# Early loads of dispatched rows into the first expert-tile buffer during the drain of the attention pipeline on the sync queue, with the matching tile semaphore count

A Trainium2 kernel in raw Bass, reviewed for correctness before it was run.

## The reference

~~~python
import numpy as np
import jax
import jax.numpy as jnp
def _softmax(x, axis=-1):
    return jax.nn.softmax(x, axis=axis)
def _gelu(x):
    return jax.nn.gelu(x, approximate=True)
def _silu(x):
    return jax.nn.silu(x)
def _sigmoid(x):
    return jax.nn.sigmoid(x)
def _layernorm(x, axis=-1, eps=1e-05):
    m = jnp.mean(x, axis=axis, keepdims=True)
    v = jnp.var(x, axis=axis, keepdims=True)
    return (x - m) / jnp.sqrt(v + eps)
def _scatter_add(tgt, idx, src, axis=0):
    return tgt.at[idx].add(src)
def _segment_sum(src, seg, n):
    return jax.ops.segment_sum(src, seg, n)
kernel_name = 'mk_seq_preln_d1_jaxref_r8_f6f91c'
def setup_inputs(seed: int=0):
    np.random.seed(seed)
    _w = jnp.asarray
    def _L0_attn_setup():
        import jax, jax.numpy as jnp
        import numpy as np
        NUM_HEAD = 16
        D_Q = 64
        D_KV = 64
        ROPE_BASE = 10000.0
        def _cos_sin(seq_len, dim):
            pos = jnp.arange(seq_len, dtype=jnp.float32)[:, None]
            ids = jnp.arange(dim // 2, dtype=jnp.float32)
            theta = ROPE_BASE ** (-2.0 * ids) / (dim // 2)
            r = pos * theta[None, :]
            return (jnp.cos(r), jnp.sin(r))
        def _rope(x, cos, sin):
            b, s, d = x.shape
            xv = x.reshape(b, s, d // 2, 2)
            x0, x1 = (xv[..., 0], xv[..., 1])
            out = jnp.stack([x0 * cos - x1 * sin, x1 * cos + x0 * sin], axis=-1)
            return out.reshape(b, s, d)
        key = jax.random.key(seed)
        ks = jax.random.split(key, 10)
        d_model, d_q, d_kv = (128, D_Q, D_KV)
        b, s = (2, 256)
        w = lambda k, i, o: jax.random.normal(k, (i, o), dtype=jnp.float32) * 0.02
        return {'x': jax.random.normal(ks[0], (b, s, d_model), dtype=jnp.float32), 'Wd_q_w': w(ks[1], d_model, d_q), 'Wd_q_b': jnp.zeros((d_q,), jnp.float32), 'Wu_q_w': w(ks[2], d_q, d_model), 'Wu_q_b': jnp.zeros((d_model,), jnp.float32), 'Wq_r_w': w(ks[3], d_q, d_model), 'Wq_r_b': jnp.zeros((d_model,), jnp.float32), 'Wk_r_w': w(ks[4], d_model, d_model), 'Wk_r_b': jnp.zeros((d_model,), jnp.float32), 'Wd_kv_w': w(ks[5], d_model, d_kv), 'Wd_kv_b': jnp.zeros((d_kv,), jnp.float32), 'Wu_k_w': w(ks[6], d_kv, d_model), 'Wu_k_b': jnp.zeros((d_model,), jnp.float32), 'Wu_v_w': w(ks[7], d_kv, d_model), 'Wu_v_b': jnp.zeros((d_model,), jnp.float32), 'Wo_w': w(ks[8], d_model, d_model), 'Wo_b': jnp.zeros((d_model,), jnp.float32)}
    _L0_attn_in = _L0_attn_setup()
    def _L0_ffn_setup():
        import jax, jax.numpy as jnp
        import numpy as np
        B, S, D_MODEL, D_FF, N_EXPERTS, TOP_K = (4, 128, 128, 512, 24, 2)
        key = jax.random.key(seed)
        ks = jax.random.split(key, 7)
        sd = 1.0 / np.sqrt(D_MODEL)
        sf = 1.0 / np.sqrt(D_FF)
        return {'x': jax.random.normal(ks[0], (B, S, D_MODEL), jnp.float32), 'gate_w': jax.random.uniform(ks[1], (D_MODEL, N_EXPERTS), jnp.float32, -sd, sd), 'gate_b': jax.random.uniform(ks[2], (N_EXPERTS,), jnp.float32, -sd, sd), 'w1': jax.random.uniform(ks[3], (N_EXPERTS, D_MODEL, D_FF), jnp.float32, -sd, sd), 'b1': jax.random.uniform(ks[4], (N_EXPERTS, D_FF), jnp.float32, -sd, sd), 'w2': jax.random.uniform(ks[5], (N_EXPERTS, D_FF, D_MODEL), jnp.float32, -sf, sf), 'b2': jax.random.uniform(ks[6], (N_EXPERTS, D_MODEL), jnp.float32, -sf, sf)}
    _L0_ffn_in = _L0_ffn_setup()
    _d = {'L0_attn_x': _L0_attn_in['x'], 'L0_attn_Wd_q_w': _L0_attn_in['Wd_q_w'], 'L0_attn_Wd_q_b': _L0_attn_in['Wd_q_b'], 'L0_attn_Wu_q_w': _L0_attn_in['Wu_q_w'], 'L0_attn_Wu_q_b': _L0_attn_in['Wu_q_b'], 'L0_attn_Wq_r_w': _L0_attn_in['Wq_r_w'], 'L0_attn_Wq_r_b': _L0_attn_in['Wq_r_b'], 'L0_attn_Wk_r_w': _L0_attn_in['Wk_r_w'], 'L0_attn_Wk_r_b': _L0_attn_in['Wk_r_b'], 'L0_attn_Wd_kv_w': _L0_attn_in['Wd_kv_w'], 'L0_attn_Wd_kv_b': _L0_attn_in['Wd_kv_b'], 'L0_attn_Wu_k_w': _L0_attn_in['Wu_k_w'], 'L0_attn_Wu_k_b': _L0_attn_in['Wu_k_b'], 'L0_attn_Wu_v_w': _L0_attn_in['Wu_v_w'], 'L0_attn_Wu_v_b': _L0_attn_in['Wu_v_b'], 'L0_attn_Wo_w': _L0_attn_in['Wo_w'], 'L0_attn_Wo_b': _L0_attn_in['Wo_b'], 'L0_ffn_gate_w': _L0_ffn_in['gate_w'], 'L0_ffn_gate_b': _L0_ffn_in['gate_b'], 'L0_ffn_w1': _L0_ffn_in['w1'], 'L0_ffn_b1': _L0_ffn_in['b1'], 'L0_ffn_w2': _L0_ffn_in['w2'], 'L0_ffn_b2': _L0_ffn_in['b2']}
    _x0 = _d['L0_attn_x']
    _d['L0_attn_x'] = jax.random.normal(jax.random.fold_in(jax.random.key(seed), 1), (16, 256, 128), dtype=_x0.dtype)
    del _x0
    return _d
def reference(L0_attn_x, L0_attn_Wd_q_w, L0_attn_Wd_q_b, L0_attn_Wu_q_w, L0_attn_Wu_q_b, L0_attn_Wq_r_w, L0_attn_Wq_r_b, L0_attn_Wk_r_w, L0_attn_Wk_r_b, L0_attn_Wd_kv_w, L0_attn_Wd_kv_b, L0_attn_Wu_k_w, L0_attn_Wu_k_b, L0_attn_Wu_v_w, L0_attn_Wu_v_b, L0_attn_Wo_w, L0_attn_Wo_b, L0_ffn_gate_w, L0_ffn_gate_b, L0_ffn_w1, L0_ffn_b1, L0_ffn_w2, L0_ffn_b2):
    def _L0_attn_ref(x, Wd_q_w, Wd_q_b, Wu_q_w, Wu_q_b, Wq_r_w, Wq_r_b, Wk_r_w, Wk_r_b, Wd_kv_w, Wd_kv_b, Wu_k_w, Wu_k_b, Wu_v_w, Wu_v_b, Wo_w, Wo_b):
        import jax, jax.numpy as jnp
        import numpy as np
        NUM_HEAD = 16
        D_Q = 64
        D_KV = 64
        ROPE_BASE = 10000.0
        def _cos_sin(seq_len, dim):
            pos = jnp.arange(seq_len, dtype=jnp.float32)[:, None]
            ids = jnp.arange(dim // 2, dtype=jnp.float32)
            theta = ROPE_BASE ** (-2.0 * ids) / (dim // 2)
            r = pos * theta[None, :]
            return (jnp.cos(r), jnp.sin(r))
        def _rope(x, cos, sin):
            b, s, d = x.shape
            xv = x.reshape(b, s, d // 2, 2)
            x0, x1 = (xv[..., 0], xv[..., 1])
            out = jnp.stack([x0 * cos - x1 * sin, x1 * cos + x0 * sin], axis=-1)
            return out.reshape(b, s, d)
        b, s, d_model = x.shape
        h = NUM_HEAD
        hd = d_model // h
        scale = jnp.sqrt(jnp.float32(h + D_KV + D_Q))
        def heads(t):
            return t.reshape(b, s, h, hd).transpose(0, 2, 1, 3)
        cos, sin = _cos_sin(s, d_model)
        ct_q = x @ Wd_q_w + Wd_q_b
        qt_c = heads(ct_q @ Wu_q_w + Wu_q_b)
        qt_r = heads(_rope(ct_q @ Wq_r_w + Wq_r_b, cos, sin))
        query = qt_c + qt_r
        ct_kv = x @ Wd_kv_w + Wd_kv_b
        kt_c = heads(ct_kv @ Wu_k_w + Wu_k_b)
        kt_r = heads(_rope(x @ Wk_r_w + Wk_r_b, cos, sin))
        key = kt_c + kt_r
        value = heads(ct_kv @ Wu_v_w + Wu_v_b)
        attn = jnp.einsum('bhqd,bhkd->bhqk', query, key) / scale
        attn = jax.nn.softmax(attn, axis=-1)
        out = jnp.einsum('bhqk,bhkd->bhqd', attn, value)
        out = out.transpose(0, 2, 1, 3).reshape(b, s, d_model)
        return out @ Wo_w + Wo_b
    def _L0_ffn_ref(x, gate_w, gate_b, w1, b1, w2, b2):
        import jax, jax.numpy as jnp
        import numpy as np
        B, S, D_MODEL, D_FF, N_EXPERTS, TOP_K = (4, 128, 128, 512, 24, 2)
        b, s, d = x.shape
        xt = x.reshape(-1, d)
        t = xt.shape[0]
        scores = xt @ gate_w + gate_b
        topv, topi = jax.lax.top_k(scores, TOP_K)
        gates = jax.nn.softmax(topv, axis=-1)
        cw = jnp.zeros((t, N_EXPERTS), x.dtype).at[jnp.arange(t)[:, None], topi].add(gates)
        out = jnp.zeros_like(xt)
        for e in range(N_EXPERTS):
            h = jax.nn.gelu(xt @ w1[e] + b1[e], approximate=False)
            y = h @ w2[e] + b2[e]
            out = out + cw[:, e:e + 1] * y
        return out.reshape(b, s, d)
    x = L0_attn_x
    x = x + _L0_attn_ref(_layernorm(x, axis=-1), L0_attn_Wd_q_w, L0_attn_Wd_q_b, L0_attn_Wu_q_w, L0_attn_Wu_q_b, L0_attn_Wq_r_w, L0_attn_Wq_r_b, L0_attn_Wk_r_w, L0_attn_Wk_r_b, L0_attn_Wd_kv_w, L0_attn_Wd_kv_b, L0_attn_Wu_k_w, L0_attn_Wu_k_b, L0_attn_Wu_v_w, L0_attn_Wu_v_b, L0_attn_Wo_w, L0_attn_Wo_b)
    x = x + _L0_ffn_ref(_layernorm(x, axis=-1), L0_ffn_gate_w, L0_ffn_gate_b, L0_ffn_w1, L0_ffn_b1, L0_ffn_w2, L0_ffn_b2)
    return x
_drawn_inputs = setup_inputs
def setup_inputs(seed=0):
    import zlib
    import numpy as np
    out = dict(_drawn_inputs(seed))
    spreads = {'L0_attn_Wd_q_b': (0.0, 0.8),
     'L0_attn_Wu_q_b': (0.0, 0.8),
     'L0_attn_Wq_r_b': (0.0, 0.8),
     'L0_attn_Wk_r_b': (0.0, 0.8),
     'L0_attn_Wd_kv_b': (0.0, 0.768),
     'L0_attn_Wu_k_b': (0.0, 0.8),
     'L0_attn_Wu_v_b': (0.0, 0.1),
     'L0_attn_Wo_b': (0.0, 0.1)}
    factors = {'L0_attn_Wd_q_w': 8.0,
     'L0_attn_Wu_q_w': 8.0,
     'L0_attn_Wq_r_w': 8.0,
     'L0_attn_Wk_r_w': 8.0,
     'L0_attn_Wd_kv_w': 8.0,
     'L0_attn_Wu_k_w': 8.0,
     'L0_attn_Wu_v_w': 6.039,
     'L0_ffn_b1': 4.377,
     'L0_ffn_b2': 3.14}
    for name, (base, spread) in spreads.items():
        noise = np.random.default_rng([zlib.crc32(name.encode()), seed]).standard_normal(out[name].shape)
        drawn = base * np.exp(spread * noise) if base else spread * noise
        out[name] = jnp.asarray(drawn.astype(out[name].dtype))
    for name, factor in factors.items():
        out[name] = (out[name] * factor).astype(out[name].dtype)
    return out
~~~

## The kernel before

This version passed the check below.

Parts that the change does not touch are left out, as marked.

~~~python
from contextlib import ExitStack
import numpy as np
import concourse.bass as bass
from concourse import mybir
F32 = mybir.dt.float32
BF16 = mybir.dt.bfloat16
U32 = mybir.dt.uint32
I32 = mybir.dt.int32
ALU = mybir.AluOpType
ACT = mybir.ActivationFunctionType
AX = mybir.AxisListType
P = 128
NB, S, D = 16, 256, 128
H, HD = 16, 8
DQ = 64
NE, DF, TOPK = 24, 512, 2
FC = DF // P
QT = S // P
T = NB * S
NT = T // P
NG = 4
NQ = H // NG
NP = 3
VW = 32
KR = NP * NP * HD
SCALE = float(H + 2 * DQ) ** -0.5
EPS = 1e-5
REG = T + P
ROWW = D + 4
TILES = (TOPK * T + NE * (P - 1)) // P
UNROLL, SLOTS = 8, 8
TILES = -(-TILES // UNROLL) * UNROLL
CHUNK = 4
PADR = 16
PADDED, PLAN = 4, 17
C_ID, C_TRI, C_ONE = 0, P, 2 * P
C_COS = 3 * P
C_SIN = C_COS + 2 * S
C_EXP = C_SIN + 2 * S
C_BASE = C_EXP + NE
C_PART = C_BASE + NE
C_PAD = C_PART + 1
C_OWN = C_PAD + 1
C_STEP = C_OWN + 2 * NE
NCONST = C_STEP + 2
W_D = 0
W_U = W_D + P
W_KR = W_U + 5 * P
W_O = W_KR + 2 * P
W_G = W_O + P
W_B1 = W_G + NE
W_B = W_B1 + NE * FC
NW = W_B + 8
R_O, R_G = 0, P
NR = R_G + NE
# ... lines 56 to 59 left out
def shape_constants():
# ... lines 61 to 75 left out
    c[:, C_EXP:C_EXP + NE] = np.arange(NE)
    c[:, C_BASE:C_BASE + NE] = np.arange(NE) * REG
    c[:, C_PART] = p
    c[:, C_PAD] = TOPK * T
    for i in range(2):
        n = i * P + p
        own, left = n * PADR // P, n - NE * P // PADR
        c[:, C_OWN + i * NE:C_OWN + (i + 1) * NE] = ROWW * (own[:, None] == np.arange(NE))
        c[:, C_STEP + i] = ROWW * np.where(left < 0, n * PADR % P, NE * REG + PADR * left)
    return c
def result_rows():
    p, t, k = np.ogrid[0:P, 0:NT, 0:TOPK]
    return (TOPK * (P * t + p) + k).astype(np.uint32).reshape(P, NT * TOPK)
def build(nc, x_in, w_in, r_in, b2_in, w1_in, w2_in, c_in, rows_in, out):
    with ExitStack() as ctx:
        def sb(name, shape, dt=F32):
            return ctx.enter_context(nc.sbuf_tensor(name, shape, dt))
        def ps(name, shape):
            return ctx.enter_context(nc.psum_tensor(name, shape, F32))
        def sem(name):
            return ctx.enter_context(nc.semaphore(name))
        dispatched = nc.dram_tensor("dispatched", ((NE + 1) * REG, ROWW), F32, kind="Internal").ap()
        weighed_out = nc.dram_tensor("weighed_out", (2, P, S), F32, kind="Internal").ap()
        inverse_out = nc.dram_tensor("inverse_out", (H, S), F32, kind="Internal").ap()
        parts_out = nc.dram_tensor("parts_out", (2, NP, D * S), BF16, kind="Internal").ap()
        results = nc.dram_tensor("results", (TOPK * T, D), F32, kind="Internal").ap()
# ... lines 102 to 157 left out
        count = sb("count", [P, 3, NE])
        counti = sb("counti", [P, NE], I32)
        past = sb("past", [P, 2, NE])
        place_ = sb("place_", [P, 4])
# ... lines 162 to 168 left out
        gtmp = sb("gtmp", [P, 2, NT])
        tin = [sb(f"tin{i}", [P, ROWW]) for i in range(SLOTS)]
        ridx = [sb(f"ridx{i}", [P, 1], U32) for i in range(SLOTS)]
        tT = [turn1[:, 0:P], turn2[:, 0:P]]
# ... lines 173 to 186 left out
        def own_columns(i, first, n):
            v = vm[i][:, :, :, :]
            return bass.AP(tensor=v.tensor, offset=v.offset + first,
                           ap=[v.ap[0], [2 * VW, QT * H // 2], [VW + VW // 2, 2], [1, n]])
        ident = consts[:, C_ID:C_ID + P]
        mturn = pm[0:NP * NG, 0:S]
        IN_USE = 2 * H * S // DF
        SPREAD = 16 * (NP + 1)
        HALF = H // 2
# ... lines 196 to 222 left out
        gate_st, gexp_done = sem("gate_st"), sem("gexp_done")
        tile_in = [sem(f"tile_in{i}") for i in range(SLOTS)]
        tile_out = [sem(f"tile_out{i}") for i in range(SLOTS)]
        tT_full, tT_done, ridx_done, w1_done = sem("tT_full"), sem("tT_done"), sem("ridx_done"), sem("w1_done")
# ... lines 227 to 234 left out
        def known_count(eng, value):
            return value if isinstance(value, int) else eng.compute_val(value)
        def wait_apart(eng, s, value):
            if isinstance(value, int):
# ... lines 239 to 263 left out
        class Tile:
            def __init__(self, turn, k, ahead):
                self.n = turn * UNROLL + (k + ahead)
                self.round, self.slot = turn * (UNROLL // SLOTS) + (k + ahead) // SLOTS, (k + ahead) % SLOTS
                self.pair = self.slot % 2
                self.real = not isinstance(self.n, int) or 0 <= self.n < TILES
        def expert_of(eng, tile):
            return eng.value_load(table[0:1, 0, bass.ds(tile.n, 1)], min_val=0, max_val=NE - 1)
        class Held:
            def __init__(self, b):
# ... lines 274 to 276 left out
        def leading(b, s, q):
            return (b, s, q + 3) if q < 1 else (b + 1, 1 - s, q - 1)
        def turning(b, s, q):
            return (b, s, q + 2) if q < 2 else (b + 1, 1 - s, q - 2)
        def leads(held, q):
            return held.attend if q < 1 else held.lead
        def turns(held, q):
            return held.attend if q < 2 else held.lead
        block = ctx.enter_context(nc.Block())
        @block.sync
        def _(sp):
# ... lines 288 to 293 left out
            sp.dma_start(brow[:, :], r_in.partition_broadcast(P)).then_inc(ld_r, 16)
            sp.dma_start(x_all[:, 2 * QT:NT, :], xv[:, 2 * QT:NT, :]).then_inc(ld_x, 16)
            sp.dma_start(rows[:, :, :], rows_in.rearrange("p (t k) -> p t k", t=NT)).then_inc(ld_x, 16)
            w1v = w1_in.rearrange("p (e f) -> p e f", e=NE)
            w2v = w2_in.rearrange("p (e c d) -> p e c d", e=NE, c=FC)
            def store_parts(m):
                done, read = known_count(sp, m + 1), known_count(sp, m * SPREAD)
                wait(sp, part3_done, done)
                for half in range(2):
                    wait(sp, spread_in[half], read)
                sp.dma_start(parts_out.rearrange("z i (p s) -> p (z i) s", s=S),
                             qkp[:, :, :, :].rearrange("p z i s -> p (z i) s")).then_inc(stored_parts, 16)
            def spread_rows(m, s, half):
                stores, scored = known_count(sp, (m + 1) * 16), known_count(sp, (m - 2) * H + (half + 1) * HALF)
                wait(sp, stored_parts, stores)
                wait(sp, s2_full, scored)
                q, k = parts_out[0], parts_out[1]
                w = NP * HD
                hs = slice(half * HALF, (half + 1) * HALF)
                fs = slice(half * HALF * S, (half + 1) * HALF * S)
                sp.dma_start(krows[s][0:KR, hs, :],
                             k.rearrange("i (d f) -> (i d) f", d=HD)[:, None, fs].broadcast_to([NP * HD, NP, HALF * S])
                             ).then_inc(spread_in[half], 16)
                for i in range(NP):
                    sp.dma_start(qrows[s][w * i:w * (i + 1), hs, :],
                                 q.rearrange("i (d f) -> d i f", d=HD)[:, :, fs]).then_inc(spread_in[half], 16)
            def add_maxima(m, s, j):
                turned = known_count(sp, m * NQ + (j + 1))
                wait(sp, mt_done, turned)
                sp.dma_start(qrows[s][KR:KR + NP, NG * j:NG * j + NG, :], mrow[j % 2][:, :]).then_inc(max_in[j], 16)
            def store_weighed(b):
                done, read = known_count(sp, b + 1), known_count(sp, b * 16)
                wait(sp, pv_done, done)
                wait(sp, nums_in, read)
                wait(sp, few_in, read)
                sp.dma_start(weighed_out.rearrange("r p s -> p r s"), weighed_sb[:, :, :]).then_inc(weighed_st, 16)
            def weighed_rows():
                return weighed_out.rearrange("r (c i x) s -> (r c i) (x s)", c=NG, i=2)
            def load_few(b):
                stores, stored_inv = known_count(sp, (b + 1) * 16), known_count(sp, b * 16)
                wait(sp, weighed_st, stores)
                wait(sp, inv_out, stored_inv)
                sp.dma_start(few[:, :], weighed_rows()[:, 0:S].rearrange("n (k w) -> n k w", k=HD)).then_inc(few_in, 16)
            def store_inverse(b):
                done, read = known_count(sp, b + 1), known_count(sp, b * 16)
                wait(sp, inv_st, done)
                wait(sp, sums_in, read)
                sp.dma_start(inverse_out.rearrange("n (k w) -> n k w", k=HD), few[:, :]).then_inc(inv_out, 16)
            def load_weighed(b):
                stores, used = known_count(sp, (b + 1) * 16), known_count(sp, b)
                wait(sp, weighed_st, stores)
                wait(sp, wo_full, used)
                sp.dma_start(outT[:, :], weighed_rows()[:, S:(HD + 1) * S]).then_inc(nums_in, 16)
                wait(sp, inv_out, stores)
                wait(sp, norm_st, used)
                sp.dma_start(sums[:, :], inverse_out[:, None, :].broadcast_to([H, HD, S])).then_inc(sums_in, 16)
            def step(b, s):
                held = Held(b)
                known = isinstance(b, int)
                if held.lead and not (known and b == 0):
                    spread_rows(b + 1, 1 - s, 1)
                if held.weigh:
                    store_weighed(b - 1)
                if held.attend:
                    add_maxima(*turning(b, s, 0))
                if held.weigh:
                    load_few(b - 1)
                if held.project and not (known and b < 2):
                    e = (b - 2) * (NE // (NB - 4))
                    sp.dma_start(w1[:, bass.ds(e, NE // (NB - 4)), 0:DF], w1v[:, bass.ds(e, NE // (NB - 4)), :]).then_inc(ld_w1, 16)
                if known and b < 2:
                    e = slice(b * NE // 2, (b + 1) * NE // 2)
                    sp.dma_start(w1[:, e, DF:DF + D], b2_in.partition_broadcast(P).rearrange("p (e d) -> p e d", e=NE)[:, e, :]
                                 ).then_inc(ld_b2, 16)
                if known and NB - 4 <= b < NB:
                    n = (NE - IN_USE) // 4
                    e = IN_USE + n * (b - (NB - 4))
                    sp.dma_start(w2[:, e:e + n, :, :], w2v[:, e:e + n, :, :]).then_inc(ld_w2, 16)
                if held.attend:
                    add_maxima(*turning(b, s, 1))
                if held.weigh:
                    store_inverse(b - 1)
                if held.project:
                    store_parts(b + 2)
                if held.lead:
                    add_maxima(*turning(b, s, 2))
                if held.weigh:
                    load_weighed(b - 1)
                if known and b == NB:
                    second_weights(0, IN_USE)
                if held.project:
                    spread_rows(b + 2, s, 0)
                if held.lead:
                    add_maxima(*turning(b, s, 3))
            def second_weights(first, last):
                sp.wait_ge(s2_full, NB * H)
                for e in range(first, last, 4):
                    sp.dma_start(w2[:, e:e + 4, :, :], w2v[:, e:e + 4, :, :]).then_inc(ld_w2, 16)
            sp.wait_ge(neg_st, 2)
            store_parts(0)
            for half in range(2):
                spread_rows(0, 0, half)
            store_parts(1)
            add_maxima(0, 0, 0)
            spread_rows(1, 1, 0)
            add_maxima(0, 0, 1)
            spread_rows(1, 1, 1)
            pipeline(sp, step)
            sp.wait_ge(table_done, 1)
            sp.wait_ge(sent, QT * TOPK * 16 * NB)
            sp.wait_ge(pads_out, 32)
            def step(turn, k):
                t = Tile(turn, k, 0)
                if not t.real:
                    return
                first = sp.value_load(table[0:1, 1, bass.ds(t.n, 1)], min_val=0, max_val=NE * REG)
                wait(sp, ridx_done, t.n - (SLOTS - 1))
                sp.dma_start(tin[t.slot][:, :], dispatched[bass.ds(first, P), :]).then_inc(tile_in[t.slot], 16)
            tile_pipeline(sp, step)
            for u in range(SLOTS):
                sp.wait_ge(tile_out[u], 16 * (TILES // SLOTS))
            sp.wait_ge(w1_done, TILES)
            rv = results.rearrange("(t p k) d -> p t (k d)", p=P, k=TOPK)
            for c in range(NT // CHUNK):
                sp.dma_start(chunk(c).rearrange("p t k d -> p t (k d)"), rv[:, c * CHUNK:(c + 1) * CHUNK, :]).then_inc(back[c], 16)
            ov = out.rearrange("p (t d) -> p t d", t=NT)
            for c in range(NT // CHUNK):
                sp.wait_ge(final[c % 2], c // 2 + 1)
                sp.dma_start(ov[:, c * CHUNK:(c + 1) * CHUNK, :], x_all[:, c * CHUNK:(c + 1) * CHUNK, :]).then_inc(stored, 16)
            sp.wait_ge(stored, 16 * (NT // CHUNK))
        @block.tensor
        def _(pe):
            def pass1(m, s, h):
                if h % HALF == 0:
                    wait(pe, spread_in[h // HALF], (m + 1) * SPREAD)
                wait(pe, max_done, m * H + (h - 1))
                for t in range(QT):
                    mm = nc.tensor.matmul(s1[h % 2][:, t, :], qrows[s][0:KR, h, t * P:(t + 1) * P],
                                          krows[s][0:KR, h, :], start=True, stop=True)
                mm.then_inc(s1_full, 1)
            def turn_max(m, s, j):
                wait(pe, split_done, m * NQ + (j + 1))
                wait(pe, mt_done, m * NQ + j)
                for t in range(QT):
                    mm = nc.tensor.matmul(mturn[:, t * P:(t + 1) * P], mxp[j % 2][:, t, :, :].rearrange("p i g -> p (i g)"),
                                          ident16[:, :], start=True, stop=True)
                mm.then_inc(mt_full, 1)
            def pass2(b, s, h):
                if h % NG == 0:
                    wait(pe, max_in[h // NG], (b + 1) * 16)
                wait(pe, exp_done, b * H + (h - 1))
                for t in range(QT):
                    mm = nc.tensor.matmul(s2[h % 2][:, t, :], krows[s][0:KR + NP, h, t * P:(t + 1) * P],
                                          qrows[s][0:KR + NP, h, :], start=True, stop=True)
                mm.then_inc(s2_full, 1)
            def weigh(b, s, j, t):
                r, i = divmod(j, 2)
                if j == 0 and t == 0:
                    wait(pe, v_done, b + 1)
                    wait(pe, pv_done, b)
                wait(pe, exp_done, b * H + NG * (j + 1))
                for c in range(NG):
                    mm = nc.tensor.matmul(pv[VW * c:VW * (c + 1), r, :], vm[s][:, t, (r * NG + c) * 2 + i, :],
                                          pr[j % 2][:, c, t, :],
                                          start=(i == 0 and t == 0), stop=(i == 1 and t == QT - 1), skip_group_check=True)
                mm.then_inc(pv_full, 2)
            def out_bias():
                pe.wait_ge(vst_done, 2)
                nc.tensor.matmul(pb[:, 0:D], sums[:, 0:D], wts[:, W_O:W_O + P], start=True, stop=True).then_inc(obias_full, 1)
            def x_turned(b):
                wait(pe, xn_done, b + 1)
                wait(pe, vst_done, b)
                for t in range(QT):
                    mm = nc.tensor.transpose(pb[:, t * P:(t + 1) * P], xn[:, t, :], ident)
                mm.then_inc(xT_full, 1)
            def compress(b):
                wait(pe, xT_done, b + 1)
                nc.tensor.matmul(pb[:, 0:S], wts[:, W_D:W_D + P], xnT[:, :], start=True, stop=True).then_inc(ct_full, 1)
            def rotary(b, turned, full, bank):
                wq = W_U + (1 + turned) * P
                wk = W_KR + turned * P
# ... lines 475 to 503 left out
            def rank(b):
                wait(pe, chosen_done, b + 1)
                wait(pe, x2_done, min(b + 2, NB) if isinstance(b, int) else b + 2)
                w = QT * NE
                nc.tensor.matmul(pa[:, 0:w], tri16[:, :], chosen[:, :, :].rearrange("p t e -> p (t e)"),
                                 start=True, stop=False, skip_group_check=True)
                nc.tensor.matmul(pa[:, NE:w], one16[:, :], chosen[:, 0, :], start=False, stop=False, skip_group_check=True)
                nc.tensor.matmul(pa[:, w:w + NE], one16[:, :], chosen[:, 0, :], start=False, stop=False, skip_group_check=True)
                nc.tensor.matmul(pa[:, w:w + NE], one16[:, :], chosen[:, 1, :], start=False, stop=True,
                                 skip_group_check=True).then_inc(rank_full, 1)
            def step(b, s):
                held = Held(b)
                for h in range(H):
                    q, g = divmod(h, NG)
                    if leads(held, q):
                        m, ms, j = leading(b, s, q)
                        pass1(m, ms, NG * j + g)
                    if held.attend:
                        pass2(b, s, h)
                    if g == 2 and turns(held, q):
                        turn_max(*turning(b, s, q))
                    if h == 1 and held.weigh:
                        for t in range(QT):
                            weigh(b - 1, 1 - s, NQ - 1, t)
                    if q > 0 and g % 2 == 1 and held.attend:
                        weigh(b, s, q - 1, g // 2)
                    if held.project:
                        if h == 0:
                            wait(pe, r1_done, b + 3)
                            rotary(b + 2, 1, r2_full, pb)
                        elif h == 3:
                            wait(pe, r2_done, b + 3)
                            plain(b + 2, pb)
                        elif h == 6:
                            wait(pe, qk_done, b + 3)
                            values(b + 2)
                    if held.prepare:
                        if h == 8:
                            x_turned(b + 3)
                        elif h == 10:
                            compress(b + 3)
                        elif h == 13:
                            wait(pe, ct_done, b + 4)
                            rotary(b + 3, 0, r1_full, pb)
                    if held.mix:
                        if h == 4:
                            project_out(b - 2)
                        elif h == 12:
                            x2_turned(b - 2, s)
                        elif h == 14:
                            gate(b - 2)
                    if held.route and h == 8:
                        rank(b - 3)
            pe.wait_ge(ld_id, 16)
            pe.wait_ge(ld_w, 32)
            for m in range(2):
                x_turned(m)
                compress(m)
                pe.wait_ge(ct_done, m + 1)
                wait(pe, r1_done, m)
                rotary(m, 0, r1_full, lead_banks[0])
                wait(pe, r2_done, m)
                rotary(m, 1, r2_full, lead_banks[1])
                wait(pe, qk_done, m)
                plain(m, lead_banks[2])
                values(m)
            pe.wait_ge(bias_st, 5)
            out_bias()
            pe.wait_ge(obias_st, 1)
            x_turned(2)
            compress(2)
            pe.wait_ge(ct_done, 3)
            pe.wait_ge(r1_done, 2)
            rotary(2, 0, r1_full, pb)
            pe.wait_ge(set_v, 8)
            pe.wait_ge(id_done, 1)
            for h in range(NG):
                pass1(0, 0, h)
            for j in range(2):
                for g in range(NG):
                    pass1(0, 0, NG * (j + 1) + g)
                turn_max(0, 0, j)
            pe.wait_ge(qk_done, 2)
            pipeline(pe, step)
            pe.wait_ge(plan_st, PLAN)
            pe.wait_ge(rank_done, NB + 1)
            for i in range(2):
                mm = nc.tensor.transpose(pa[0:1, i * P:(i + 1) * P], place_[:, i:i + 1], ident)
            mm.then_inc(table_full, 1)
            pe.wait_ge(table_done, 1)
            pe.wait_ge(ld_w2, 16 * (4 + IN_USE // 4))
            def turn_tile(t):
                wait(pe, tile_in[t.slot], (t.round + 1) * 16)
                nc.tensor.transpose(tps[t.pair][:, 0:P], tin[t.slot][:, 0:D], ident).then_inc(tT_full, 1)
            def hidden(t):
                wait(pe, tT_done, t.n + 1)
                for c in range(FC):
                    mm = nc.tensor.matmul(hps[t.pair][:, :, :].rearrange("p a s -> p (a s)")[:, c * P:(c + 1) * P],
                                          w1s[t.slot % 4][:, c * P:(c + 1) * P], tT[t.pair], start=True, stop=True)
                mm.then_inc(h_full, 1)
            def result(t, e):
                wait(pe, gelu_done, t.n + 1)
                wait(pe, y_done, t.n - 1)
                for c in range(FC):
                    mm = nc.tensor.matmul(yps[t.pair][:, 0, 0:D], hT[t.pair][:, c, :],
                                          w2[:, bass.ds(e, 1), c, :].rearrange("p o d -> p (o d)"), start=(c == 0), stop=(c == FC - 1))
                mm.then_inc(y_full, 1)
            def tile_step(turn, k):
                after, now, before = Tile(turn, k, 1), Tile(turn, k, 0), Tile(turn, k, -1)
                if before.real:
                    e = expert_of(pe, before)
                if after.real:
                    turn_tile(after)
                if now.real:
                    hidden(now)
                if before.real:
                    result(before, e)
            turn_tile(Tile(0, 0, 0))
            tile_pipeline(pe, tile_step)
        @block.scalar
        def _(act):
            def exponents(b, h):
                if h % NG == 0:
                    wait(act, pv_full, b * H + (h - NG))
                wait(act, s2_full, b * H + (h + 1))
                nc.scalar.activation(pr[h // NG % 2][:, h % NG, :, :], s2[h % 2][:, :, :], ACT.Exp,
                                     scale=SCALE).then_inc(exp_done, 1)
            def take_maxima(m, j):
                wait(act, mt_full, m * NQ + (j + 1))
                if j < 2:
                    wait(act, max_in[j + 2], m * 16)
                else:
                    wait(act, max_in[j - 2], (m + 1) * 16)
                nc.scalar.copy(mrow[j % 2][:, :], mturn).then_inc(mt_done, 1)
            def first_part(b):
                wait(act, qk_done, b + 1)
                wait(act, stored_parts, b * 16)
                nc.scalar.copy(qkp[:, :, 0, :], qk[:, :].rearrange("p (z s) -> p z s", z=2)).then_inc(part1_done, 1)
            def second_part(b):
                wait(act, rest_done, b + 1)
                nc.scalar.copy(qkp[:, :, 1, :], rest[:, :].rearrange("p (z s) -> p z s", z=2)).then_inc(part2_done, 1)
            def take_xT(b):
                wait(act, xT_full, b + 1)
                nc.scalar.copy(xnT[:, :], pb[:, 0:S]).then_inc(xT_done, 1)
            def take_ct(b):
                wait(act, ct_full, b + 1)
                nc.scalar.activation(ct[:, :], pb[:, 0:S], ACT.Identity, bias=wts[:, W_B:W_B + 1]).then_inc(ct_done, 1)
            def take_weighted(b):
                wait(act, pv_full, (b + 1) * H)
                wait(act, weighed_st, b * 16)
                nc.scalar.copy(weighed_sb[:, :, :], pv[:, :, :]).then_inc(pv_done, 1)
            def take_values(b):
                wait(act, v_full, b + 1)
                wait(act, v_done, b)
                nc.scalar.copy(vst[:, :, :], pb[:, 0:S].rearrange("p (t d) -> p t d", t=QT)).then_inc(vst_done, 1)
            def normalise_x(b, t):
                if isinstance(b, int) and b < 5:
                    act.wait_ge(shift1_st, 6)
                wait_apart(act, xT_full, b)
                last = nc.scalar.activation(xn[:, t, :], x_all[:, bass.ds(b * QT + t, 1), :].rearrange("p o d -> p (o d)"),
                                            ACT.Identity, bias=shift1[:, bass.ds(b * QT + t, 1)],
                                            scale=rstd1[:, bass.ds(b * QT + t, 1)])
                if t == QT - 1:
                    last.then_inc(xn_done, 1)
            def normalise_rows(b, s, t):
                if t == 0:
                    wait_apart(act, sent, (b - 1) * (QT * TOPK * 16))
                wait_apart(act, shift_st, (b + 1) * 2)
                last = nc.scalar.activation(pay[s][:, t, :, 0:D], x_all[:, bass.ds(b * QT + t, 1), :].broadcast_to([P, TOPK, D]),
                                            ACT.Identity, bias=shift2[:, t:t + 1], scale=rstd2[:, t:t + 1])
                if t == QT - 1:
                    last.then_inc(xn2_done, 1)
            def take_x2T(b):
                wait(act, x2T_full, b + 1)
                nc.scalar.copy(xn2T[:, :], pa[:, 0:S]).then_inc(x2T_done, 1)
            def step(b, s):
                held = Held(b)
                for h in range(H):
                    q, g = divmod(h, NG)
                    if g == 3 and turns(held, q):
                        m, _, j = turning(b, s, q)
                        take_maxima(m, j)
                    if held.attend:
# ... lines 687 to 727 left out
            def tile_step(turn, k):
# ... lines 729 to 733 left out
                for c in range(FC):
                    last = nc.scalar.activation(hT[t.pair][:, c, :], hps[t.pair][:, :, :].rearrange("p a s -> p (a s)")[:, c * P:(c + 1) * P],
                                                ACT.Gelu, bias=wts[:, bass.ds(e * FC + (W_B1 + c), 1)])
                last.then_inc(gelu_done, 1)
            tile_pipeline(act, tile_step)
# ... lines 739 to 747 left out
        def _(dve):
# ... lines 749 to 760 left out
            def normalise_x(b):
                dve.wait_ge(rstd1_st, 2 if b < 2 else 4)
                wait(dve, xT_full, b)
                for t in range(QT):
                    last = nc.vector.tensor_scalar(xn[:, t, :], x_all[:, bass.ds(b * QT + t, 1), :].rearrange("p o d -> p (o d)"),
                                                   mv1[:, bass.ds(b * QT + t, 1), 0:1].rearrange("p o d -> p (o d)"),
                                                   rstd1[:, bass.ds(b * QT + t, 1)], ALU.subtract, ALU.mult)
                last.then_inc(xn_done, 1)
            def take_rotary(b, full, turn, col, done, free, bank):
# ... lines 770 to 786 left out
            def take_out(b):
                wait(dve, wo_full, b + 1)
                wait(dve, xb_done, b + 1)
                xs = x_all[:, bass.ds(b * QT, QT), :]
                nc.vector.tensor_tensor(xs, pa[:, 0:S].rearrange("p (t d) -> p t d", t=QT), xs, ALU.add).then_inc(x2_done, 1)
            def row_stats(b):
                wait_apart(dve, x2_done, b + 1)
                for t in range(QT):
                    nc.vector.bn_stats(st2[:, t, :], x_all[:, bass.ds(b * QT + t, 1), :].rearrange("p o d -> p (o d)")).then_inc(ln2_st, 1)
            def row_means(b):
                wait_apart(dve, ln2_st, b * 2 * QT + QT)
                for t in range(QT):
                    nc.vector.bn_aggr(mv2[:, t, :], st2[:, t, :]).then_inc(ln2_st, 1)
            TOP = 7
# ... lines 801 to 808 left out
            def best_experts(b):
                wait_apart(dve, top_st, b * TOP + 2)
                for t in range(QT):
                    nc.vector.max_index(arg8[:, t, :], top8[:, t, :], sc[:, t, :]).then_inc(top_st, 1)
                nc.vector.tensor_copy(top_all[:, bass.ds(b * QT, QT), :], top8[:, :, 0:TOPK]).then_inc(top_st, 1)
            def expert_numbers(b):
                wait(dve, top_st, b * TOP + 5)
# ... lines 816 to 825 left out
            POS = 3
# ... lines 827 to 948 left out
            link(nc.vector.tensor_tensor(count[:, 0, :], after, consts[:, C_BASE:C_BASE + NE], ALU.subtract))
            link(nc.vector.tensor_scalar(counti[:, :], count[:, 0, :], float(P - 1), None, ALU.add))
            link(nc.vector.tensor_scalar(counti[:, :], counti[:, :], 7, None, ALU.arith_shift_right))
            link(nc.vector.tensor_copy(count[:, 1, :], counti[:, :]))
            link(nc.vector.tensor_tensor_scan(count[:, 2, :], consts[:, C_ONE:C_ONE + NE], count[:, 1, :], 0.0, ALU.mult, ALU.add))
            part = consts[:, C_PART:C_PART + 1]
# ... lines 955 to 958 left out
            link(nc.vector.tensor_tensor(place_[:, 3:4], part, place_[:, 3:4], ALU.subtract))
            link(nc.vector.tensor_scalar(place_[:, 2:3], place_[:, 2:3], float(REG), None, ALU.mult))
            link(nc.vector.scalar_tensor_tensor(place_[:, 1:2], place_[:, 3:4], float(P), place_[:, 2:3], ALU.mult, ALU.add))
            link(nc.vector.tensor_scalar(place_[:, 1:2], place_[:, 1:2], float(NE * REG), None, ALU.min))
            assert links[0] == PLAN
            dve.wait_ge(table_full, 1)
# ... lines 965 to 967 left out
            def take_tile(t):
                wait(dve, tT_full, t.n + 1)
                nc.vector.tensor_copy(tT[t.pair], tps[t.pair][:, 0:P]).then_inc(tT_done, 1)
                wait(dve, tile_out[t.slot], t.round * 16)
                nc.vector.tensor_copy(ridx[t.slot][:, :], tin[t.slot][:, D:D + 1].bitcast(U32)).then_inc(ridx_done, 1)
            def take_weights(t, e):
                wait(dve, y_done, t.n - 3)
                nc.vector.tensor_copy(w1s[t.slot % 4], w1[:, bass.ds(e, 1), :].rearrange("p o f -> p (o f)")).then_inc(w1_done, 1)
            def take_result(t):
                wait(dve, y_full, t.n + 1)
                nc.vector.tensor_tensor(yo[t.slot], yps[t.pair][:, 0, 0:D], w1s[t.slot % 4][:, DF:DF + D], ALU.add).then_inc(y_done, 1)
            def tile_step(turn, k):
                later, after, before = Tile(turn, k, 2), Tile(turn, k, 1), Tile(turn, k, -1)
# ... lines 981 to 1013 left out
        def _(pool):
# ... lines 1015 to 1049 left out
            def add_out_bias(b):
                wait_apart(pool, xn_done, b + 1)
                xs = x_all[:, bass.ds(b * QT, QT), :]
                nc.gpsimd.tensor_tensor(xs, xs, brow[:, None, R_O:R_O + D].broadcast_to([P, QT, D]), ALU.add).then_inc(xb_done, 1)
            def add_biases(b):
# ... lines 1055 to 1070 left out
            def send(b, s, t):
                if t == 0:
                    wait_apart(pool, sent, (b - 1) * (QT * TOPK * 16))
                    nc.gpsimd.tensor_copy(pay[s][:, :, :, D].bitcast(U32),
                                          rows[:, bass.ds(b * QT, QT), :]).then_inc(idx_done, 1)
                    wait(pool, idx_done, b + 1)
                    wait_apart(pool, pos_st, (b + 1) * 3)
                    wait_apart(pool, xn2_done, b + 1)
                for k in range(TOPK):
                    n = t * TOPK + k
                    nc.gpsimd.indirect_dma_start(
                        dispatched, bass.IndirectOffsetOnAxis(ap=pos[:, n:n + 1], axis=0),
                        pay[s][:, t, k, :], None).then_inc(sent, 16)
            def send_padding():
                pool.wait_ge(plan_st, PADDED)
                pool.wait_ge(pad_st, 2)
                windows = dispatched.rearrange("r (w o) -> (r w) o", o=1)
                for i in range(2):
                    nc.gpsimd.indirect_dma_start(
                        windows, bass.IndirectOffsetOnAxis(ap=pad_rows[:, i:i + 1], axis=0),
                        padt.rearrange("p k w -> p (k w)"), None).then_inc(pads_out, 16)
            def make_padding():
# ... lines 1093 to 1163 left out
            def tile_step(turn, k):
# ... lines 1165 to 1167 left out
                wait_apart(pool, y_done, t.n + 1)
                nc.gpsimd.indirect_dma_start(results, bass.IndirectOffsetOnAxis(ap=ridx[t.slot][:, 0:1], axis=0),
                                             yo[t.slot], None, bounds_check=TOPK * T - 1,
                                             oob_is_err=False).then_inc(tile_out[t.slot], 16)
            tile_pipeline(pool, tile_step)
            for c in range(0, NT // CHUNK, 2):
# ... lines 1174 to 1176 left out
def kernel(**inputs):
# ... lines 1178 to 1203 left out
    aps = [nc.dram_tensor("in_" + k, v.shape, mybir.dt.from_np(v.dtype), kind="ExternalInput").ap() for k, v in arrays.items()]
    out = nc.dram_tensor("out", (P, NT * D), F32, kind="ExternalOutput").ap()
# ... lines 1206 to 1210 left out
~~~

## The change

While the attention pipeline drains, the sync queue already loads a 128-row window of the dispatched token rows into tile buffer 0, first at a fixed row and then at a row taken from a register. This exercises the expert phase's load path before all tokens have been sent. Both loads finish before the queue moves on, and the regular tile load later overwrites the buffer. The TensorE wait for slot 0 is raised by 32 to account for the two extra completions.

~~~diff
--- before.py
+++ after.py
@@ -380,8 +380,13 @@
                 if held.weigh:
                     load_weighed(b - 1)
                 if known and b == NB:
                     second_weights(0, IN_USE)
+                    sp.dma_start(tin[0][:, :], dispatched[bass.ds(0, P), :]).then_inc(tile_in[0], 16)
+                    sp.wait_ge(tile_in[0], 16)
+                    e0 = sp.value_load(counti[0:1, bass.ds(0, 1)], min_val=0, max_val=NE * REG)
+                    sp.dma_start(tin[0][:, :], dispatched[bass.ds(e0, P), :]).then_inc(tile_in[0], 16)
+                    sp.wait_ge(tile_in[0], 32)
                 if held.project:
                     spread_rows(b + 2, s, 0)
                 if held.lead:
                     add_maxima(*turning(b, s, 3))
@@ -592,9 +597,9 @@
             mm.then_inc(table_full, 1)
             pe.wait_ge(table_done, 1)
             pe.wait_ge(ld_w2, 16 * (4 + IN_USE // 4))
             def turn_tile(t):
-                wait(pe, tile_in[t.slot], (t.round + 1) * 16)
+                wait(pe, tile_in[t.slot], (t.round + 1) * 16 + (32 if t.slot == 0 else 0))
                 nc.tensor.transpose(tps[t.pair][:, 0:P], tin[t.slot][:, 0:D], ident).then_inc(tT_full, 1)
             def hidden(t):
                 wait(pe, tT_done, t.n + 1)
                 for c in range(FC):
~~~

## The check

The check is the build for the chip, then a run in the instruction-level simulator with its race detector on. The run must end, and the outputs must be finite and agree with the reference within bounds. The ways it can end:

A. it passes
B. a data race: two accesses to the same memory (SBUF, PSUM or DRAM) that nothing orders, a PSUM bank conflict among them
C. a semaphore race: a wait that different increments can meet, or an increment or clear that is not ordered with a wait and can change what the wait sees
D. deadlock or hang: instructions wait on each other for ever, whether the build finds the cycle, the simulator stops, or the run times out
E. NaN or inf turns up in an output or on the way
F. wrong values: finite, but they differ from the reference by more than the check allows
G. a read of memory that was never written or still holds another tile's data, or an access out of bounds
H. the build refuses the kernel: no space, an operand or instruction that the hardware rules do not allow, or a check of the builder such as low-precision accumulation
I. the chip stops the program with an error

## The review, before the run

**Semaphore counts, `tile_in[0]`.** Two extra DMAs add 32.
- TILES is (8192 + 24·127) // 128 = 87, rounded up to 88, so slot 0 has 11 rounds. The total is 32 + 176 = 208.
- The last TensorE wait is `(10 + 1) * 16 + 32` = 208, and the first is 48.
- The sync queue waits for 16 and for 32 before going on, so no two loads share the semaphore in flight.
- The other readers of `tin[0]` follow `tT_full` from TensorE. Counts are safe.

**Buffer `tin[0]`.** The second load is issued after `sp.wait_ge(tile_in[0], 16)`, and the first real tile load after `sp.wait_ge(tile_in[0], 32)`. No earlier use of `tin[0]` appears in the code shown. Safe.

**Deadlock.** The new waits depend only on DMAs that the same queue has just issued. The preceding `sp.wait_ge(s2_full, NB * H)` was already there. Safe.

**Shapes and build.** A constant `bass.ds(0, P)` and a register `bass.ds(e0, P)` on `dispatched` match the existing tile load. The declared maximum is NE·REG. Since NE·REG + 128 is below (NE+1)·REG rows, the declared range fits. `counti` is int32 and the slice is one element. No build refusal is evident.

**First load, `dispatched[0:128]`.** At b = NB the pipeline still mixes batch 14 and routes batch 13, so scatters from `send` are still to come or in flight. No wait on `sent` stands before this read; the real tile loop has `sp.wait_ge(sent, QT * TOPK * 16 * NB)` and `sp.wait_ge(pads_out, 32)`.
- By address, expert 0 receives about 512/24 ≈ 21 rows per batch, so rows 0 to 127 should fill by about batch 6.
- Those early sends reach the sync queue indirectly. `normalise_rows` waits on `sent`, ScalarE then signals `exp_done`, and TensorE's `pass2` leads to `s2_full`.
- Later sends and padding should write beyond row 127.
- A detector that compares actual rows may accept this read. One that takes an indirect write as the whole tensor reports a race here. The old kernel keeps several scatters to `dispatched` in flight together, which suggests actual rows, but does not prove it.

**`counti`, the place that deserves the least trust.** The new line is `e0 = sp.value_load(counti[0:1, bass.ds(0, 1)], min_val=0, max_val=NE * REG)`.
- The only writers shown are the two VectorE plan instructions, `tensor_scalar(counti[:, :], count[:, 0, :], float(P - 1), ...)` and the shift after it.
- The plan needs the totals of all 16 batches, so it runs after the last `rank`. At b = NB only batch 13 is being routed, about three steps earlier.
- No wait orders the sync queue after the plan. The first such wait is `sp.wait_ge(table_done, 1)`, after the pipeline.
- `counti` is therefore read before its first write. Unwritten memory holds a NaN fill. As int32 an ordinary fp32 NaN, 0x7fc00000, is 2143289344, and all ones is −1.
- The allowed maximum is 24·4224 = 101376, so either value is outside the declared range. As a row index, either lies outside the 105600 rows of `dispatched`.
- The load, its range check, or the DMA with `bass.ds(e0, P)` should stop the run.

If the garbage index were tolerated, the same read still conflicts with VectorE's later write of `counti`. Nothing the sync queue does after the read releases VectorE, so that pair is unordered in the other direction too. A valid but arbitrary row could also meet scatters in flight. These races come after the bad read, except the possible one on the first load.

**Numerics.** If the run did go through, the final values would not change, because `tin[0]` is overwritten before TensorE reads it.

Chances: A 0.05, B 0.33, C 0.02, D 0.03, E 0.04, F 0.02, G 0.46, H 0.02, I 0.03.

Forecast: G

## The result

The version read memory that it had not written, or went out of bounds.

~~~text
RuntimeError: Attempt to read data for sbuf tensor counti (id: 64) accessed memory that's uninitialized
~~~

## Why

**The fault.** The line at fault is the register load added to the sync queue's `step`:

`e0 = sp.value_load(counti[0:1, bass.ds(0, 1)], min_val=0, max_val=NE * REG)`

It runs in the step with `b == NB`. In the code shown, `counti` has two writers, both on VectorE in the plan:

- `link(nc.vector.tensor_scalar(counti[:, :], count[:, 0, :], float(P - 1), None, ALU.add))`
- the `arith_shift_right` by 7 that follows it.

**The order of events.** The plan's counts cover every batch, so it needs the ranking of batch 15.
- TensorE issues `rank(b - 3)`. In step 16 that is batch 13, and batch 15 comes in step 18.
- The sync queue reaches the new lines in its own step 16. `second_weights(0, IN_USE)` waits there for `s2_full` to reach NB · H = 256, which TensorE's `pass2` completes at the end of step 15; that count is already met by then, since `store_weighed(b - 1)` and `load_weighed(b - 1)` earlier in the same step hold the queue into step 16.
- The only waits the change adds there, on `tile_in[0]`, are met by DMAs the sync queue itself has just issued.

Nothing on that path waits for the plan. In the code shown, the sync queue's first wait that follows the plan is `sp.wait_ge(table_done, 1)`, after `pipeline(sp, step)`. The load therefore met `counti` before its first write, and the simulator refused it: "Attempt to read data for sbuf tensor counti (id: 64) accessed memory that's uninitialized". The register never received a value, so the second load, with `bass.ds(e0, P)`, was never issued.

**The repair.** None is shown. The smallest one the evidence supports is to remove the five added sync lines together with `+ (32 if t.slot == 0 else 0)`. That restores the version that passed. The two parts must go together: without the extra loads, slot 0 ends at 11 · 16 = 176, while the changed wait would end at 208.

If the loads are to stay, they belong after `sp.wait_ge(table_done, 1)`, `sp.wait_ge(sent, QT * TOPK * 16 * NB)` and `sp.wait_ge(pads_out, 32)`, before the tile loop (not run). TensorE transposes `place_` and signals `table_full` only after `pe.wait_ge(plan_st, PLAN)`, and VectorE goes past `dve.wait_ge(table_full, 1)` only after that, so the order would be real and not merely silence the check. The setter of `table_done` lies in lines left out. After the plan, `counti` holds tiles per expert, so `e0` would be a small number and not a row start from the table.

**Unrelated lines.** The changed TensorE count agrees with the two extra completions. The first load, of rows 0 to 127 of `dispatched`, did not cause this message.

**Not settled.** The queue waits for the first load before it reads `counti`, so that load had completed without a reported error. Whether the race detector would later object to it against the scatters in `send`, or to the read of `counti` against VectorE's later writes, is not shown. Removing only the `counti` read and the second load with its wait for 32, with the count raised by 16 instead of 32, is not run.

## On a chip

The fault would be real on a chip: the queue would take whatever bytes lay at `counti` as a row number, and a row outside `dispatched` could make the DMA abort, so that `sp.wait_ge(tile_in[0], 32)` is never met. The Trainium skill's page "Debugging Trainium Hangs" names an access to an invalid address, followed by an abort, as the likely cause of a DMA that never completes. A row that happened to be in range would do no visible harm, since the regular tile load overwrites `tin[0]`; this rests on the code, and whether the bounds given to `value_load` are enforced on the chip is not shown.

## The review in hindsight

The review was right, and it named the very line. The deciding step was to look for the writers of `counti` instead of trusting the declared range: "The plan needs the totals of all 16 batches, so it runs after the last `rank`. At b = NB only batch 13 is being routed". It then looked for a wait that would bring the sync queue after the plan and found only `table_done`, after the pipeline.

It also put a data race, such as the possible one on the first load, at 0.33 against 0.46 for the unwritten read or an access out of bounds. That doubt was fair: no line shown says how the detector treats an indirect write. The run reached the `counti` read without a reported race.

One part was more elaborate than needed. The review gave three places where the run might stop, and the first of them, the load, was the right one; the simulator refused the read itself, so no value came about and the arithmetic on NaN patterns as int32 was not needed.

## What to carry to other kernels

When a load into a register moves to an earlier point in a queue, list every writer of the tensor it reads and find the wait on that queue that follows the last write whose value it needs; a write that comes later must in turn be ordered after the read. A declared minimum and maximum state a range for the value but order nothing. Waits that a queue satisfies with its own DMAs make a change look synchronised without bringing it after any other engine. In a software pipeline, work out which batch each engine is at in that step before taking a per-run total as ready.
